# A change to a kernel

A Trainium2 kernel in raw Bass. Each change is traced through the code before it is run; then its result is given, and at the end why.

## The kernel

This version passes the check below. Parts that the changes do not touch are left out, as marked.

~~~python
from contextlib import ExitStack
import concourse.bass as bass
from concourse import mybir
fp32 = mybir.dt.float32
bf16 = mybir.dt.bfloat16
u32 = mybir.dt.uint32
ALU = mybir.AluOpType
ACT = mybir.ActivationFunctionType
AX = mybir.AxisListType
P = 128
B, C = 16, 256
NG, GB = 4, 4
GT = GB * P
# ... lines 14 to 17 left out
NE, EH = 8, 352
NH = -(-EH // P)
CAP = B * P // NE
SLOTS = NE * CAP
# ... lines 22 to 25 left out
    return min(P, n - i * P)
class Chain:
    def __init__(self, eng, sem, start=0):
        self.eng, self.sem, self.start, self.n = eng, sem, start, 0
    def do(self, ins):
        ins.then_inc(self.sem, 1)
        self.n += 1
        return self.n
    def wait(self, n=None):
        self.eng.wait_ge(self.sem, self.start + (self.n if n is None else n))
def flamingo_kernel(nc, x, ctx, mask, g_xattn, g_ffn, time_decay, time_first, gate_wT, up_wT, down_wT,
                    gate_s, up_s, down_s, wqT, bq, wkT, bk, wvT, bv, Wg, W1, W3, W2, sw1, sw3, sw2, out):
    stack_scr = nc.dram_tensor("stack_scr", [2, 6, P, T], bf16).ap()
# ... lines 39 to 46 stand in the diff
    with ExitStack() as keep:
        def sb(name, shape, dt=fp32, where=keep):
            return where.enter_context(nc.sbuf_tensor(name, shape, dt))
        def sem(name, where=keep):
            return where.enter_context(nc.semaphore(name))
        psum = keep.enter_context(nc.psum_tensor("psum", [P, 8 * 512], fp32))
        bank = [psum[:, i * 512:(i + 1) * 512] for i in range(8)]
        X = sb("X", [P, B, C])
        ident = sb("ident", [P, P])
        tg = sb("tg", [P, 4])
        neghalf = sb("neghalf", [P, GB])
        stats = sb("stats", [P, GB, 6])
        mv = sb("mv", [P, GB, 2])
        veps = sb("veps", [P, GB])
        rstd = sb("rstd", [P, GB])
        wsh1 = sb("wsh1", [P, 2, EH])
        wsh3 = sb("wsh3", [P, 2, EH])
        wsh2 = sb("wsh2", [P, NH, C])
        wgt = sb("wgt", [P, 2, 32])
        wq = sb("wq", [P, P])
        wk = sb("wk", [P, P])
        wv = sb("wv", [P, P])
# ... lines 69 to 81 stand in the diff
        stats4 = sb("stats4", [P, B, 6])
        mv4 = sb("mv4", [P, B, 2])
        veps4 = sb("veps4", [P, B])
        rstd4 = sb("rstd4", [P, B])
        m_ln = sem("m_ln")
        m_var = sem("m_var")
        m_rstd = sem("m_rstd")
        m_z4 = sem("m_z4")
# ... lines 90 to 98 stand in the diff
            ch.wait(last)
            alone(ch.eng)
            for i in range(n):
                last = ch.do(ch.eng.bn_aggr(mv[:, i, :], stats[:, i, :]))
            ch.wait()
            return ch.eng.tensor_scalar(veps[:, 0:n], mv[:, 0:n, 1], EPS, None, ALU.add)
        def layer_norm_steps(ch, src, dst, n, s_var, s_rstd, nth):
            layer_norm_stats(ch, src, n).then_inc(s_var, 1)
            ch.eng.wait_ge(s_rstd, nth)
            for i in range(n):
                last = ch.eng.tensor_scalar(dst(i), src(i), mv[:, i, 0:1], rstd[:, i:i + 1],
                                            ALU.subtract, ALU.mult)
                if i < n - 1:
# ... lines 112 to 114 left out
        def power_step(eng, n, s_var, s_rstd, nth):
            eng.wait_ge(s_var, nth)
            eng.tensor_tensor(rstd[:, 0:n], veps[:, 0:n], neghalf[:, 0:n], ALU.pow).then_inc(s_rstd, 1)
        def dve_statistics(ch, g):
            tiles = range(GB * g, GB * (g + 1))
            for t in tiles:
                ch.do(ch.eng.bn_stats(stats4[:, t, :], X[:, t, :]))
            ch.wait()
            for t in tiles:
                ch.do(ch.eng.bn_aggr(mv4[:, t, :], stats4[:, t, :]))
            ch.wait()
            ch.eng.tensor_scalar(veps4[:, GB * g:GB * (g + 1)], mv4[:, GB * g:GB * (g + 1), 1], EPS, None, ALU.add)\
                .then_inc(m_var, 1)
# ... lines 128 to 134 stand in the diff
            pool.wait_ge(m_var, g + 1)
            pool.tensor_tensor(rstd4[:, GB * g:GB * (g + 1)], veps4[:, GB * g:GB * (g + 1)], neghalf[:, :],
                               ALU.pow).then_inc(m_rstd, 1)
        def pe_turn4(pe, g, h, to):
            pe.wait_ge(m_z4, g + 1)
            if g > 0:
                pe.wait_ge(m_zt, 2 * g + h - 1)
            for b in range(GB):
                last = pe.transpose(to[:, b * P:(b + 1) * P], Z4[:, GB * g + b, h * P:(h + 1) * P], ident[:])
            last.then_inc(m_z4T, 1)
        def dve_turn4(dve, g, h, to):
            dve.wait_ge(m_z4T, 2 * g + h + 1)
            dve.tensor_copy(ZT4[:, h, GT * g:GT * (g + 1)], to).then_inc(m_zt, 1)
        with ExitStack() as part:
            wkv = part.enter_context(ExitStack())
            def sbp(name, shape, dt=fp32):
                return sb(name, shape, dt, part)
            def sbw(name, shape, dt=fp32):
                return sb(name, shape, dt, wkv)
            def semp(name):
                return sem(name, part)
            at_one = []
            def primed(name):
                at_one.append(semp(name))
                return at_one[-1]
            hgs = sbp("hgs", [P, NI])
            hgu = sbp("hgu", [P, NI])
            HP = sbp("HP", [P, 8, GT])
            CV = sbw("CV", [P, GB, C])
            dsb = sbw("dsb", [P, C])
# ... lines 165 to 174 left out
            DEC = sbw("DEC", [P, 2, GT])
# ... lines 176 to 179 left out
            Z1 = sbw("Z1", [P, GB, C])
# ... lines 181 to 184 left out
            SA = sbw("SA", [P, 2, GT])
            SB = sbw("SB", [P, 2, GT])
            NUM = sbw("NUM", [P, 2, GT])
            DEN = sbw("DEN", [P, 2, GT])
            Y = sbw("Y", [P, 2, GT])
# ... lines 190 to 201 left out
            s_zero = semp("s_zero")
# ... lines 203 to 208 left out
            s_vT = primed("s_vT")
# ... lines 210 to 223 left out
            s_h = primed("s_h")
            s_dn = primed("s_dn")
            s_x2 = primed("s_x2")
# ... lines 227 to 257 left out
            def dve_scans(dve, g, h):
                n = 2 * g + h
                flat = lambda t: t[:, h, :, :].rearrange("p b t -> p (b t)")
                dve.tensor_tensor_scan(out=SB[:, h, :], data0=DEC[:, h, :], data1=flat(EA), initial=0.0,
                                       op0=ALU.mult, op1=ALU.add).then_inc(s_scan, 1)
                dve.wait_ge(s_pab, 2 * n + 1)
                dve.tensor_tensor_scan(out=SA[:, h, :], data0=DEC[:, h, :], data1=flat(PA), initial=0.0,
                                       op0=ALU.mult, op1=ALU.add).then_inc(s_scan, 1)
            def pool_sums(pool, g, h):
                n = 2 * g + h
                flat = lambda t: t[:, h, :, :].rearrange("p b t -> p (b t)")
                pool.wait_ge(s_scan, 2 * n + 1)
                pool.tensor_tensor(DEN[:, h, :], SB[:, h, :], flat(EB), ALU.add).then_inc(s_den, 1)
                pool.wait_ge(s_scan, 2 * n + 2)
                pool.tensor_tensor(NUM[:, h, :], SA[:, h, :], flat(PB), ALU.add).then_inc(s_num, 1)
# ... lines 273 to 281 left out
            def pe_wkv_out(pe, g):
                pe.wait_ge(s_y, 2 * g + 2)
                for k in range(2):
                    for b in range(2):
                        for h in range(2):
                            i = 2 * k + b
                            last = pe.transpose(WB[k][:, b * C + h * P:b * C + (h + 1) * P],
                                                Y[:, h, i * P:(i + 1) * P], ident[:])
                    last.then_inc(s_yT, 1)
            def dve_x1(dve, g):
                for k in range(2):
                    dve.wait_ge(s_yT, 2 * g + k + 1)
                    xs = X[:, bass.ds(GB * g + 2 * k, 2), :].rearrange("p b c -> p (b c)")
                    dve.scalar_tensor_tensor(out=xs, in0=WB[k][:, :], scalar=tg[:, 0:1], in1=xs,
                                             op0=ALU.mult, op1=ALU.add).then_inc(s_x1, 1)
            CH1 = 2 * LN_STEPS(GB) + NI
            xt_tile = lambda g: (lambda i: X[:, bass.ds(GB * g + i, 1), :].rearrange("p b c -> p (b c)"))
# ... lines 299 to 303 left out
            def dve_ln2(dve, ch, g):
                dve.wait_ge(s_x1, 2 * g + 2)
                dve.wait_ge(s_z2T, 2 * g)
                alone(dve)
# ... lines 308 to 337 left out
            def dve_h1(dve, ch, g, i):
                m = width(i, INTER)
                dve.wait_ge(s_th, NI * g + i + 1)
                ch.do(dve.scalar_tensor_tensor(out=H1[0:m, i % 2, :], in0=TH[0:m, i % 2, :], scalar=1.0,
                                               in1=bank[2 * (i % 2)][0:m, :], op0=ALU.add, op1=ALU.mult))
            def dve_h(dve, ch, g, i):
# ... lines 344 to 346 left out
                ch.wait()
# ... lines 348 to 350 left out
            def pe_down(pe, g, t, DB, between=None):
# ... lines 352 to 354 left out
                for i in range(NI):
                    m = width(i, INTER)
                    last = pe.matmul(DB[t // 2][:, (t % 2) * C:(t % 2 + 1) * C], HP[0:m, i, t * P:(t + 1) * P],
# ... lines 358 to 362 left out
            def dve_x2(dve, g, DB, ks=(0, 1)):
                for k in ks:
                    dve.wait_ge(s_dn, 1 + 2 * g + k + 1)
                    xs = X[:, bass.ds(GB * g + 2 * k, 2), :].rearrange("p b c -> p (b c)")
                    dve.scalar_tensor_tensor(out=xs, in0=DB[k][:, :], scalar=tg[:, 2:3], in1=xs,
                                             op0=ALU.mult, op1=ALU.add).then_inc(s_x2, 1)
            N_SMALL, N_ROWS, N_ZERO = 13, 9, SLOTS // P // 2
            with nc.Block() as block:
                @block.sync
                def _(sp):
                    for primed_sem in at_one:
                        sp.sem_inc(primed_sem, 1)
                    def load_x(g):
                        sp.dma_start(X[:, bass.ds(GB * g, GB), :], xt[:, bass.ds(GB * g, GB), :]).then_inc(s_x, 16)
                    def load_ctx(g):
                        sp.dma_start(CV[:, :, :], ct[:, bass.ds(GB * g, GB), :]).then_inc(s_c, 16)
# ... lines 379 to 401 left out
                    for dst, src in ((wk[:], wkT), (wv[:], wvT),
                                     (wgt[:, :, 0:NE], Wg.rearrange("(h p) e -> p h e", p=P)),
# ... lines 404 to 408 left out
                    with sp.Fori(1, NG) as g:
                        sp.wait_ge(s_vT, 1 + 2 * g)
                        load_x(g)
                        load_ctx(g)
                    sp.wait_ge(s_mp, 1)
                    every = lambda part, n: mparts[:, part[0], part[1], :].unsqueeze(1).broadcast_to([B, n, T])
                    rows = [(qrow_scr[:, 0:3, :], every((0, 0), 3)), (qrow_scr[:, 3:5, :], every((0, 1), 2)),
                            (qrow_scr[:, 5:6, :], every((0, 2), 1)), (qrow_scr[:, 6:9, :], mparts[:, 1, :, :]),
                            (qrow_scr[:, 9:12, :].rearrange("b r t -> b (r t)"), zeros[0:B, 0:3 * T // 2].bitcast(bf16)),
                            (krow_scr[:, 0:3, :], mparts[:, 2, :, :]), (krow_scr[:, 3:5, :], mparts[:, 2, 0:2, :]),
                            (krow_scr[:, 5:6, :], every((2, 0), 1)), (krow_scr[0, 6:12, :], onesb[:])]
                    assert len(rows) == N_ROWS
                    for dst, src in rows:
                        sp.dma_start(dst, src).then_inc(s_mst, 16)
# ... lines 423 to 430 stand in the diff
                    act.activation(tg[:], gates[:], ACT.Tanh).then_inc(s_act0, 1)
                    act.activation(tdx[:], td[:], ACT.Exp).then_inc(s_act0, 1)
                    act.wait_ge(s_act0, 2)
                    act.activation(decay[:], tdx[:], ACT.Exp, scale=-1.0).then_inc(s_act0, 1)
                    act.wait_ge(s_dv0, 2)
                    act.wait_ge(s_pool0, 5)
                    act_exps(act, 0, 0)
                    act_exps(act, 0, 1)
                    act.wait_ge(s_dv0, 4)
                    with act.Fori(0, NG - 1) as g:
                        act_zt(act, g)
                        for i in range(NI):
# ... lines 443 to 447 left out
                def _(pool):
# ... lines 449 to 455 left out
                    pool.memset(zeros[:], 0.0).then_inc(s_pool0, 1)
# ... lines 457 to 467 left out
                    with pool.Fori(0, NG - 1) as g:
# ... lines 469 to 475 left out
                def _(pe):
# ... lines 477 to 485 left out
                    with pe.Fori(0, NG - 1) as g:
# ... lines 487 to 498 left out
                def _(dve):
                    ch = Chain(dve, s_dvech)
                    dve.wait_ge(s_mask, 16)
                    for j, (mul, add) in enumerate(((-NEG, 0.0), (NEG, -NEG), (-1.0, 1.0))):
                        ch.do(dve.tensor_scalar(mtmp[:, j, :], mrow[:], mul, add, ALU.mult, ALU.add))
                    def mask_part(r):
                        ch.wait()
# ... lines 506 to 510 left out
                        ch.wait()
# ... lines 512 to 528 left out
                    ch.wait()
# ... lines 530 to 541 left out
                    dve.tensor_tensor(dw[:, 0:NI - 1, :], dw[:, 0:NI - 1, :],
                                      dsb[:, :].unsqueeze(1).broadcast_to([P, NI - 1, C]), ALU.mult).then_inc(s_dv0, 1)
# ... lines 544 to 547 left out
                    with dve.Fori(0, NG - 1) as g:
# ... lines 549 to 562 left out
                    after_wkv.append(before + CH1 * (NG - 1))
                    dve.wait_ge(s_x2, 1 + 2 * (NG - 1))
            wkv.close()
            with ExitStack() as att:
                def sbp(name, shape, dt=fp32):
                    return sb(name, shape, dt, att)
                def semp(name):
                    return sem(name, att)
# ... lines 571 to 625 left out
                def xb(b):
                    return X[:, bass.ds(b, 1), :].rearrange("p b c -> p (b c)")
# ... lines 628 to 693 left out
                def dve_stats(dve, ch, b, step):
                    if step == 0:
                        ch.do(dve.bn_stats(stats[:, 0, :], xb(b)))
                    elif step == 1:
                        ch.wait()
                        alone(dve)
                        ch.do(dve.bn_aggr(mv[:, 0, :], stats[:, 0, :]))
                    else:
                        ch.wait()
                        dve.tensor_scalar(veps[:, 0:1], mv[:, 0:1, 1], EPS, None, ALU.add).then_inc(a_var, 1)
# ... lines 704 to 710 left out
                def dve_vf(dve, b):
# ... lines 712 to 714 left out
                    dve.tensor_tensor(VF[:, :, :], MISC[:, 0:T].rearrange("p (s c) -> p s c", s=2),
                                      bvb[:, :].unsqueeze(1).broadcast_to([P, 2, P]), ALU.add).then_inc(a_vf, 1)
                def dve_reduce(dve, g, k, h, SBK=SBK):
# ... lines 718 to 721 left out
                    dve.tensor_reduce(MX[:, par, h, :], SBK[h % 2][:, :].rearrange("p (a s) -> p a s", a=2),
                                      axis=AX.X, op=ALU.max).then_inc(a_red, 1)
# ... lines 724 to 732 left out
                def dve_factors(dve, ch, b):
                    ch.wait()
                    for tt in range(2):
                        rd = RD[:, tt, :, :].rearrange("p j i -> p (j i)")
                        ch.do(dve.tensor_scalar(rd, rd, maskT[:, tt, bass.ds(b, 1)], tg[:, 1:2], ALU.mult, ALU.mult))
                def dve_y(dve, ch, b):
                    ch.wait()
# ... lines 740 to 749 left out
                def dve_x3(dve, b):
                    dve.wait_ge(a_yo, b + 1)
                    dve.tensor_tensor(xb(b), xb(b), MISC[:, 0:T], ALU.add).then_inc(a_x3, 1)
# ... lines 753 to 792 left out
                def pool_vp(pool, g, k):
# ... lines 794 to 797 left out
                    for st in range(2):
                        for i in range(4):
# ... lines 800 to 802 left out
                            last = pool.tensor_tensor(dst, src, maskT[:, st, bass.ds(b, 1)].unsqueeze(2)
                                                      .broadcast_to([P, 4, 8]), ALU.mult)
                    last.then_inc(a_vp, 1)
                def pool_np(pool, pch, b):
# ... lines 807 to 809 left out
                    nil = zeros[0:2 * HEADS, 0:P]
                    for r in range(2):
                        if r > 0:
                            pch.wait()
                        pch.do(pool.tensor_tensor(NP[:, r, :], NM[:], nil, ALU.add))
                        pch.wait()
# ... lines 816 to 821 left out
                def sp_ctx(sp, g, k):
                    sp.dma_start(CX[:, k, :], ctx[bass.ds(GB * g + k, 1), :, :].rearrange("b p c -> (b p) c")).then_inc(a_cx[k], 16)
                    sp.dma_start(MB[:, k, :], mask[bass.ds(GB * g + k, 1), :].broadcast_to([P, T])).then_inc(a_cx[k], 16)
                def sp_rows(sp, g, k):
                    b = GB * g + k
                    if later(b - 2):
                        sp.wait_ge(a_s, HEADS * (b - 1) + 1)
                        alone(sp)
                    rows = lambda scr_, n: scr_[bass.ds(b, 1), 0:n, :].rearrange("b r t -> (b r) t").unsqueeze(1)\
# ... lines 831 to 833 left out
                def sp_store(sp, g, k):
                    b = GB * g + k
                    sp.wait_ge(a_rest, 2 * b + 2)
                    alone(sp)
# ... lines 838 to 841 left out
                def sp_fill(sp, g, k):
                    sp.wait_ge(a_scr, 16 * (GB * g + k + 1))
                    alone(sp)
# ... lines 845 to 850 left out
                def sp_max_store(sp, g, k):
                    b = GB * g + k
                    sp.wait_ge(a_np, b + 1)
                    alone(sp)
                    sp.dma_start(max_scr[k % 2].rearrange("r p c -> p r c"), NP[:, :, :]).then_inc(a_mscr, 16)
                def sp_max_fill(sp, g, k):
                    sp.wait_ge(a_mscr, 16 * (GB * g + k + 1))
                    alone(sp)
# ... lines 859 to 864 left out
                def turns(eng, slot, start, group):
# ... lines 866 to 872 left out
                    with eng.Fori(0, NG - 1) as g:
# ... lines 874 to 876 left out
                    ch = group(NG - 1)
                    for k in range(GB):
                        turn(ch, NG - 1, k)
                PRO = [bank[4], bank[5]]
                DB = [bank[2], bank[3]]
                G3 = NG - 1
                LN4, TURN4 = 3, 9
                def zero(eng, stacked, k):
                    eng.memset(stacked[:, k, :, :].rearrange("p h t -> p (h t)").bitcast(fp32), 0.0).then_inc(a_zero[k], 1)
                with nc.Block() as block:
                    @block.sync
                    def _(sp):
# ... lines 889 to 902 left out
                        def sp_batch(g, k, last):
                            if not last:
                                sp.wait_ge(a_vps, GB * g + k + 1)
                                alone(sp)
# ... lines 907 to 916 left out
                        with sp.Fori(0, NG - 1) as g:
                            for k in range(GB):
                                sp_batch(g, k, False)
                        for k in range(GB):
                            sp_batch(NG - 1, k, True)
                    @block.scalar
                    def _(act):
# ... lines 924 to 936 left out
                        act.wait_ge(s_dn, 1 + 2 * NG)
# ... lines 938 to 951 left out
                    def _(pool):
# ... lines 953 to 955 left out
                        for b in range(AHEAD_V):
# ... lines 957 to 959 left out
                            if b == 0:
                                pch.do(pool.memset(VP[:, :, :, :, :], 0.0))
                                pch.wait()
# ... lines 963 to 966 left out
                                pch.wait()
# ... lines 968 to 989 left out
                    def _(pe):
# ... lines 991 to 1031 left out
                        pe.wait_ge(s_x2, 1 + 2 * NG)
# ... lines 1033 to 1134 left out
        with ExitStack() as part:
            def sbp(name, shape, dt=fp32):
                return sb(name, shape, dt, part)
            def semp(name):
                return sem(name, part)
            at_one = []
            def primed(name):
                at_one.append(semp(name))
                return at_one[-1]
            LT = sbp("LT", [P, GT])
            L = sbp("L", [P, B, NE])
            LX = sbp("LX", [P, B, NE])
# ... lines 1147 to 1149 left out
            rev = sbp("rev", [P, B, NE], mybir.dt.int32)
            revf = sbp("revf", [P, B, NE])
            tok = sbp("tok", [P, B], mybir.dt.int32)
            tokf = sbp("tokf", [P, B])
            key = sbp("key", [P, B, NE])
            kmax = sbp("kmax", [P, B])
            OH = sbp("OH", [P, B, NE])
            OHB = sbp("OHB", [P, NE, B], bf16)
            tri = sbp("tri", [P, P], bf16)
            ones = sbp("ones", [P, P], bf16)
            carry = sbp("carry", [P, NE, B])
            INC = sbp("INC", [P, NE, B])
            TOT = sbp("TOT", [P, NE, B])
            POS = sbp("POS", [P, NE, B])
            pos = sbp("pos", [P, B])
# ... lines 1165 to 1179 stand in the diff
            GT_ = sbp("GT_", [P, B, C])
            m_pool = semp("m_pool")
            m_dve = semp("m_dve")
            m_lg = semp("m_lg")
            m_lt = semp("m_lt")
            m_lb = semp("m_lb")
            m_lx = semp("m_lx")
            m_ex = semp("m_ex")
            m_oh = semp("m_oh")
            m_cum = semp("m_cum")
            m_flat = semp("m_flat")
            m_scat = semp("m_scat")
            m_gu = semp("m_gu")
            m_th = semp("m_th")
            m_h = semp("m_h")
            m_dn = primed("m_dn")
            m_xs = primed("m_xs")
            e_w = [semp(f"e_w{s}") for s in range(2)]
            e_xd = [semp(f"e_xd{s}") for s in range(2)]
            e_xT = semp("e_xT")
            e_xt = semp("e_xt")
            e_gu = semp("e_gu")
            e_th = semp("e_th")
# ... lines 1203 to 1209 stand in the diff
            flat2 = lambda t: t[:, :, :].rearrange("p a b -> p (a b)")
            with nc.Block() as block:
                @block.sync
                def _(sp):
                    for primed_sem in at_one:
                        sp.sem_inc(primed_sem, 1)
                    def load_w13(e, s):
                        for dst, src in ((WE1[:, s, :, :], W1), (WE3[:, s, :, :], W3)):
                            sp.dma_start(dst, src[bass.ds(e, 1), :, :].rearrange("e (h p) i -> p (e h) i", p=P))\
                              .then_inc(e_w[s], 16)
                    def load_w2(e, s):
                        sp.dma_start(WE2[:, s, 0:2, :], W2[bass.ds(e, 1), 0:2 * P, :]
                                     .rearrange("e (i p) c -> p (e i) c", p=P)).then_inc(e_w[s], 16)
                        sp.dma_start(WE2[0:EH - 2 * P, s, 2, :], W2[bass.ds(e, 1), 2 * P:EH, :]
                                     .rearrange("e p c -> (e p) c")).then_inc(e_w[s], 16)
                    def load_tokens(e, s):
                        sp.dma_start(XD[:, s, :, :], dispatched[bass.ds(CAP * e, CAP), :]
                                     .rearrange("(a p) c -> p a c", p=P)).then_inc(e_xd[s], 16)
                    for s in range(2):
                        load_w13(s, s)
                        load_w2(s, s)
# ... lines 1231 to 1259 stand in the diff
                    pool.memset(carry[:, :, 1:B], 1.0).then_inc(m_pool, 1)
                    pool.iota(rev[:], pattern=[[0, B], [-1, NE]], base=NE, channel_multiplier=0).then_inc(m_pool, 1)
                    pool.iota(tok[:], pattern=[[P, B]], base=SLOTS, channel_multiplier=1).then_inc(m_pool, 1)
                    pool.wait_ge(m_pool, 6)
                    pool.tensor_copy(revf[:], rev[:]).then_inc(m_pool, 1)
                    pool.tensor_copy(tokf[:], tok[:]).then_inc(m_pool, 1)
                    pool.affine_select(out=tri[:], in_=tri[:], compare_op=ALU.is_gt, fill=0.0, base=0,
# ... lines 1267 to 1282 stand in the diff
                        m = width(i, EH)
                        act.wait_ge(m_gu, NH * g + i + 1)
                        if not first:
                            act.wait_ge(m_h, NH * (g - 1) + i + 1)
                        act.activation(TH[0:m, i, :], bank[2 * i][0:m, :], ACT.Tanh, scale=0.5).then_inc(m_th, 1)
                    tanh_shared(0, 0, first=True)
                    tanh_shared(0, 1, first=True)
                    act.wait_ge(m_lg, 1)
                    act.activation(LT[:], bank[6], ACT.Copy).then_inc(m_lt, 1)
                    act.wait_ge(m_lx, 1)
                    act.activation(flat2(LX), flat2(LX), ACT.Exp).then_inc(m_ex, 1)
                    tanh_shared(0, 2, first=True)
                    with act.Fori(1, NG) as g:
                        for i in range(NH):
                            tanh_shared(g, i)
                    def turn_tokens(e, s):
                        act.wait_ge(e_xT, e + 1)
                        act.activation(XT[:, s, :, :].rearrange("p h t -> p (h t)"), bank[4], ACT.Copy).then_inc(e_xt, 1)
                    def tanh_expert(e, i, first=False):
                        m = width(i, EH)
                        act.wait_ge(e_gu, NH * e + i + 1)
                        if not first:
                            act.wait_ge(e_h, NH * (e - 1) + i + 1)
                        act.activation(TH[0:m, i, 0:CAP], bank[i][0:m, 0:CAP], ACT.Tanh, scale=0.5).then_inc(e_th, 1)
# ... lines 1307 to 1313 stand in the diff
                    for i in range(NH):
                        tanh_expert(0, i, first=True)
                    turn_tokens(1, 1)
                    def step(e2, s, last=False):
                        e = 2 * e2 + s
                        tanh_expert(e + 1, 0)
                        result(e2, s)
                        tanh_expert(e + 1, 1)
                        if not last:
                            turn_tokens(e + 2, s)
                        tanh_expert(e + 1, 2)
                    with act.Fori(0, NE // 2 - 1) as e2:
                        for s in range(2):
                            step(e2, s)
                    step(NE // 2 - 1, 0, last=True)
                    result(NE // 2 - 1, 1)
                @block.tensor
                def _(pe):
                    def gu_shared(g, i, side, first=False):
# ... lines 1333 to 1335 left out
                        for h in range(2):
                            last = pe.matmul(bank[2 * i + side][0:m, :], (wsh1, wsh3)[side][:, h, i * P:i * P + m],
                                             ZT4[:, h, bass.ds(GT * g, GT)], start=(h == 0), stop=(h == 1))
                        if side == 1:
                            last.then_inc(m_gu, 1)
                    def down_shared(g):
                        pe.wait_ge(m_h, NH * g + NH)
                        pe.wait_ge(m_xs, 1 + 2 * g)
                        for k in range(2):
                            for b in range(2):
                                t = 2 * k + b
                                for i in range(NH):
                                    m = width(i, EH)
                                    last = pe.matmul(bank[6 + k][:, b * C:(b + 1) * C], HS[0:m, i, t * P:(t + 1) * P],
# ... lines 1350 to 1353 left out
                    for h in range(2):
                        pe_turn4(pe, NG - 1, h, bank[6 + h])
                    for side in range(2):
                        gu_shared(0, 1, side, first=True)
                    pe.wait_ge(m_zt, 2 * NG)
                    for h in range(2):
                        for g in range(NG):
                            last = pe.matmul(bank[6][32 * g:32 * g + 32, :], wgt[:, h, :], ZT4[:, h, GT * g:GT * (g + 1)],
# ... lines 1362 to 1370 left out
                    pe.wait_ge(m_pool, 9)
                    pe.matmul(bank[6][:, 0:NE * B], tri[:], flat2(OHB), start=True, stop=True)
                    pe.matmul(bank[6][:, NE * B:2 * NE * B], ones[:], flat2(OHB), start=True, stop=True).then_inc(m_cum, 1)
                    with pe.Fori(0, NG - 1) as g:
                        for side in range(2):
                            gu_shared(g + 1, 0, side)
                        pe.wait_ge(m_flat, 1)
# ... lines 1378 to 1381 left out
                    down_shared(NG - 1)
                    def turn_tokens(e2, s):
                        e = 2 * e2 + s
                        pe.wait_ge(e_xd[s], 16 * (e2 + 1))
                        if not isinstance(e, int) or e > 0:
                            pe.wait_ge(e_xt, e)
                        for h in range(2):
                            for a in range(2):
                                last = pe.transpose(bank[4][:, h * CAP + a * P:h * CAP + (a + 1) * P],
                                                    XD[:, s, a, h * P:(h + 1) * P], ident[:])
                        last.then_inc(e_xT, 1)
                    def gu_expert(e2, s, i, first=False):
                        e = 2 * e2 + s
                        m = width(i, EH)
                        if i == 0:
                            pe.wait_ge(e_xt, e + 1)
                            pe.wait_ge(e_w[s], 64 * (e2 + 1))
                        if not first:
                            pe.wait_ge(e_h, NH * (e - 1) + i + 1)
                        for w, lo in ((WE1, 0), (WE3, CAP)):
                            for h in range(2):
                                last = pe.matmul(bank[i][0:m, lo:lo + CAP], w[:, s, h, i * P:i * P + m],
                                                 XT[:, s, h, :], start=(h == 0), stop=(h == 1))
                        last.then_inc(e_gu, 1)
                    def down_expert(e, s):
                        pe.wait_ge(e_h, NH * e + NH)
                        pe.wait_ge(e_oe, 1 + e)
                        for a in range(2):
                            for i in range(NH):
                                m = width(i, EH)
                                last = pe.matmul(bank[6][:, a * C:(a + 1) * C], HE[0:m, i, a * P:(a + 1) * P],
# ... lines 1413 to 1418 left out
                    pe.wait_ge(m_xs, 1 + 2 * NG)
                    def step(e2, s, last=False):
                        e = 2 * e2 + s
                        ahead = (e2 + (s + 1) // 2, (s + 1) % 2)
# ... lines 1423 to 1425 left out
                        if not last:
                            turn_tokens(e2 + 1, s)
                        gu_expert(*ahead, 2)
                    with pe.Fori(0, NE // 2 - 1) as e2:
                        for s in range(2):
                            step(e2, s)
                    step(NE // 2 - 1, 0, last=True)
                    down_expert(NE - 1, 1)
                @block.vector
                def _(dve):
                    ch = Chain(dve, m_dve)
                    def hidden_shared(ch, g, i):
                        m = width(i, EH)
                        dve.wait_ge(m_th, NH * g + i + 1)
                        ch.do(dve.scalar_tensor_tensor(out=H1[0:m, i, :], in0=TH[0:m, i, :], scalar=1.0,
                                                       in1=bank[2 * i][0:m, :], op0=ALU.add, op1=ALU.mult))
                        ch.wait()
                        dve.scalar_tensor_tensor(out=HS[0:m, i, :], in0=H1[0:m, i, :], scalar=0.5,
                                                 in1=bank[2 * i + 1][0:m, :], op0=ALU.mult, op1=ALU.mult).then_inc(m_h, 1)
                    dve_statistics(Chain(dve, m_ln, (NG - 1) * 2 * GB), NG - 1)
                    dve_normalise(dve, NG - 1)
                    hidden_shared(ch, 0, 0)
# ... lines 1448 to 1453 stand in the diff
                                          bank[7].rearrange("p (b g c) -> p b g c", b=GB, g=NG)[:, :, :, 0:NE]))
                    ch.wait()
                    ch.do(dve.tensor_reduce(mxl[:], L[:], axis=AX.X, op=ALU.max))
                    ch.wait()
                    dve.tensor_tensor(LX[:], L[:], over_e(mxl), ALU.subtract).then_inc(m_lx, 1)
                    ch.do(dve.tensor_tensor(key[:], L[:], over_e(mxl), ALU.is_equal))
                    ch.wait()
                    dve.wait_ge(m_pool, 9)
                    ch.do(dve.tensor_tensor(key[:], key[:], revf[:], ALU.mult))
                    ch.wait()
                    ch.do(dve.tensor_reduce(kmax[:], key[:], axis=AX.X, op=ALU.max))
                    ch.wait()
                    ch.do(dve.tensor_tensor(OH[:], key[:], over_e(kmax), ALU.is_equal))
                    ch.wait()
                    dve.tensor_copy(OHB[:].rearrange("p e b -> p b e"), OH[:]).then_inc(m_oh, 1)
                    dve.wait_ge(m_ex, 1)
                    ch.do(dve.tensor_reduce(sml[:], LX[:], axis=AX.X, op=ALU.add))
                    ch.wait()
                    ch.do(dve.reciprocal(gate[:], sml[:]))
                    dve.wait_ge(m_cum, 1)
                    ch.do(dve.tensor_copy(flat2(TOT), bank[6][:, NE * B:2 * NE * B]))
                    ch.wait()
                    ch.do(dve.tensor_tensor_scan(out=flat2(INC), data0=flat2(carry), data1=flat2(TOT), initial=0.0,
                                                 op0=ALU.mult, op1=ALU.add))
                    ch.wait()
                    ch.do(dve.tensor_tensor(flat2(POS), flat2(INC), flat2(TOT), ALU.subtract))
                    ch.wait()
                    ch.do(dve.tensor_tensor(flat2(POS), flat2(POS), bank[6][:, 0:NE * B], ALU.add))
                    ch.wait()
                    ch.do(dve.tensor_tensor(key[:], OH[:], POS[:].rearrange("p e b -> p b e"), ALU.mult))
                    ch.wait()
                    ch.do(dve.tensor_reduce(pos[:], key[:], axis=AX.X, op=ALU.add))
                    ch.wait()
                    ch.do(dve.tensor_scalar(keepm[:], pos[:], float(CAP), None, ALU.is_lt))
                    ch.do(dve.tensor_scalar(flat[:], kmax[:], -float(CAP), float(SLOTS), ALU.mult, ALU.add))
                    ch.wait()
                    ch.do(dve.tensor_tensor(flat[:], flat[:], pos[:], ALU.add))
                    ch.wait()
                    ch.do(dve.tensor_tensor(flat[:], flat[:], tokf[:], ALU.subtract))
                    ch.wait()
                    ch.do(dve.tensor_tensor(flat[:], flat[:], keepm[:], ALU.mult))
                    ch.wait()
# ... lines 1496 to 1504 stand in the diff
                    def add_shared(g):
                        for k in range(2):
                            dve.wait_ge(m_dn, 1 + 2 * g + k + 1)
                            xs = X[:, bass.ds(GB * g + 2 * k, 2), :].rearrange("p b c -> p (b c)")
                            dve.scalar_tensor_tensor(out=xs, in0=bank[6 + k], scalar=tg[:, 3:4], in1=xs,
                                                     op0=ALU.mult, op1=ALU.add).then_inc(m_xs, 1)
                    hidden_shared(ch, 0, 2)
                    before = ch.n
                    with dve.Fori(0, NG - 1) as g:
                        ch = Chain(dve, m_dve, before + NH * g)
                        add_shared(g)
                        for i in range(NH):
                            hidden_shared(ch, g + 1, i)
                    add_shared(NG - 1)
                    before += NH * (NG - 1)
                    def hidden_expert(ch, e, i):
                        m = width(i, EH)
                        dve.wait_ge(e_th, NH * e + i + 1)
                        ch.do(dve.scalar_tensor_tensor(out=H1[0:m, i, 0:CAP], in0=TH[0:m, i, 0:CAP], scalar=1.0,
                                                       in1=bank[i][0:m, 0:CAP], op0=ALU.add, op1=ALU.mult))
                        if i == 0:
                            dve.wait_ge(e_dn, 1 + e)
                        ch.wait()
                        dve.scalar_tensor_tensor(out=HE[0:m, i, :], in0=H1[0:m, i, 0:CAP], scalar=0.5,
                                                 in1=bank[i][0:m, CAP:2 * CAP], op0=ALU.mult, op1=ALU.mult).then_inc(e_h, 1)
# ... lines 1530 to 1539 stand in the diff
                                                 op0=ALU.mult, op1=ALU.add).then_inc(m_out, 1)
def kernel(**inputs):
    import numpy as _np
    import concourse.bacc as _bacc
    from concourse import mybir as _mybir
    from concourse.bass_utils import run_bass_kernel_spmd as _run
    a = {k: _np.asarray(v) for k, v in inputs.items()}
    column = lambda v: v.reshape(-1, P).T
    by_dim = _np.arange(P).reshape(HEADS, HD).T.reshape(-1)
    laid = {
        "x": a["x"], "ctx": a["ctx_2048"], "mask": a["mask_Bx1x2048_fk1"].reshape(B, T),
        "g_xattn": a["g_xattn"], "g_ffn": a["g_ffn"],
        "time_decay": column(a["L0_xattn_time_decay"]), "time_first": column(a["L0_xattn_time_first"]),
        "gate_wT": a["L0_ffn_gate_w"].T, "up_wT": a["L0_ffn_up_w"].T, "down_wT": a["L0_ffn_down_w"].T,
        "gate_s": a["L0_ffn_gate_s"], "up_s": a["L0_ffn_up_s"], "down_s": a["L0_ffn_down_s"],
# ... lines 1555 to 1562 left out
    for name, v in laid.items():
        arrays[f"in_{name}"] = _np.ascontiguousarray(v)
        args.append(nc.dram_tensor(f"in_{name}", v.shape, _mybir.dt.from_np(v.dtype), kind="ExternalInput").ap())
    args.append(nc.dram_tensor("out_x", (B, P, C), fp32, kind="ExternalOutput").ap())
# ... lines 1567 to 1569 left out
~~~

## The check

Each version is built for the chip and then run in the instruction-level simulator with its race detector on. The run must end, and the outputs must be finite and agree with the reference within bounds. A version can fail by a data race, a semaphore race, a deadlock, NaN or inf, wrong values, a read of memory that it has not written, or a refusal by the build. The simulator fills memory that was never written with NaN and refuses most reads of bytes that still belong to an earlier tile.

## Change 1, to the kernel above

~~~diff
--- before.py
+++ after.py
@@ -39,8 +39,8 @@
     max_scr = nc.dram_tensor("max_scr", [2, 3, 2 * HEADS, P], bf16).ap()
     qrow_scr = nc.dram_tensor("qrow_scr", [B, 12, T], bf16).ap()
     krow_scr = nc.dram_tensor("krow_scr", [B, 12, T], bf16).ap()
-    dispatched = nc.dram_tensor("dispatched", [SLOTS + B * P, C], fp32).ap()
-    expert_out = nc.dram_tensor("expert_out", [SLOTS, C], fp32).ap()
+    dispatched = nc.dram_tensor("dispatched", [SLOTS + B * P, C + 1], fp32).ap()
+    combined = nc.dram_tensor("combined", [1 + B * P, C], fp32).ap()
     xt = x.rearrange("b p c -> p b c")
     ct = ctx.rearrange("b p c -> p b c")
     ot = out.rearrange("b p c -> p b c")
@@ -69,13 +69,13 @@
         bqk = sb("bqk", [P, 2])
         bvb = sb("bvb", [P, P])
         maskT = sb("maskT", [P, 2, B])
-        zeros = sb("zeros", [P, 2 * C])
+        zeros = sb("zeros", [P, 2 * (C + 1)])
         space_w = sb("space_w", [P, 4 * INTER + NI * C])
         space_a = sb("space_a", [P, 4, 2 * GT])
         gw = space_w[:, 0:2 * INTER].rearrange("p (h i) -> p h i", h=2)
         uw = space_w[:, 2 * INTER:4 * INTER].rearrange("p (h i) -> p h i", h=2)
         dw = space_w[:, 4 * INTER:].rearrange("p (i c) -> p i c", c=C)
-        Z4 = space_w[:, 0:B * C].rearrange("p (b c) -> p b c", c=C)
+        Z4 = space_w[:, 0:B * (C + 1)].rearrange("p (b c) -> p b c", c=C + 1)
         Z2 = space_a[:, 0, :].rearrange("p (b c) -> p b c", b=GB)
         ZT, TH, H1 = (space_a[:, i, :].rearrange("p (h t) -> p h t", h=2) for i in (1, 2, 3))
         ZT4 = space_a[:, :, :].rearrange("p a t -> p (a t)").rearrange("p (h t) -> p h t", h=2)
@@ -90,9 +90,9 @@
         m_z4T = sem("m_z4T")
         m_zt = sem("m_zt")
         s_late = sem("s_late")
-        s_alone = {e: sem(f"s_alone_{e}") for e in ("sp", "dve", "pe")}
+        s_alone = {e: sem(f"s_alone_{e}") for e in ("sp", "dve", "pe", "pool")}
         def alone(eng):
-            eng.sem_inc(s_alone[{nc.sync: "sp", nc.vector: "dve", nc.tensor: "pe"}[eng]], 1)
+            eng.sem_inc(s_alone[{nc.sync: "sp", nc.vector: "dve", nc.tensor: "pe", nc.gpsimd: "pool"}[eng]], 1)
         def layer_norm_stats(ch, src, n):
             for i in range(n):
                 last = ch.do(ch.eng.bn_stats(stats[:, i, :], src(i)))
@@ -128,7 +128,7 @@
         def dve_normalise(dve, g):
             dve.wait_ge(m_rstd, g + 1)
             for t in range(GB * g, GB * (g + 1)):
-                last = dve.tensor_scalar(Z4[:, t, :], X[:, t, :], mv4[:, t, 0:1], rstd4[:, t:t + 1],
+                last = dve.tensor_scalar(Z4[:, t, 0:C], X[:, t, :], mv4[:, t, 0:1], rstd4[:, t:t + 1],
                                          ALU.subtract, ALU.mult)
             last.then_inc(m_z4, 1)
         def pool_power4(pool, g):
@@ -423,8 +423,11 @@
                     dz = dispatched[0:SLOTS, :].rearrange("(p a b) c -> a p (b c)", p=P, b=2)
                     for a in range(N_ZERO):
                         sp.dma_start(dz[a], zeros[:, :]).then_inc(s_zero, 16)
+                    cz = combined[1:, :].rearrange("(p a b) c -> a p (b c)", p=P, b=2)
+                    for a in range(N_ZERO):
+                        sp.dma_start(cz[a], zeros[:, 0:2 * C]).then_inc(s_zero, 16)
                     sp.wait_ge(s_mst, 16 * N_ROWS)
-                    sp.wait_ge(s_zero, 16 * N_ZERO)
+                    sp.wait_ge(s_zero, 2 * 16 * N_ZERO)
                 @block.scalar
                 def _(act):
                     act.wait_ge(s_ld, 16 * N_SMALL)
@@ -1165,15 +1168,14 @@
             keepm = sbp("keepm", [P, B])
             flat = sbp("flat", [P, B])
             flat_u = sbp("flat_u", [P, B], u32)
-            from_u = sbp("from_u", [P, B], u32)
-            fromf = sbp("fromf", [P, B])
             TH = sbp("THs", [P, NH, GT])
             H1 = sbp("H1s", [P, NH, GT])
             HS = sbp("HS", [P, NH, GT])
             WE1 = sbp("WE1", [P, 2, 2, EH])
             WE3 = sbp("WE3", [P, 2, 2, EH])
             WE2 = sbp("WE2", [P, 2, NH, C])
-            XD = sbp("XD", [P, 2, 2, C])
+            XD = sbp("XD", [P, 2, 2, C + 1])
+            to_u = sbp("to_u", [P, 2, 2], u32)
             XT = sbp("XT", [P, 2, 2, CAP])
             HE = sbp("HE", [P, NH, CAP])
             OE = sbp("OE", [P, 2, 2, C])
@@ -1203,7 +1205,9 @@
             e_h = semp("e_h")
             e_dn = primed("e_dn")
             e_oe = primed("e_oe")
-            e_st = [primed(f"e_st{s}") for s in range(2)]
+            e_sc = [semp(f"e_sc{s}") for s in range(2)]
+            e_done = semp("e_done")
+            m_id = semp("m_id")
             m_gath = [semp(f"m_gath{g}") for g in range(NG)]
             m_out = semp("m_out")
             m_stored = semp("m_stored")
@@ -1231,29 +1235,30 @@
                     sp.wait_ge(m_scat, 16 * B)
                     for s in range(2):
                         load_tokens(s, s)
-                    def store(e2, s):
-                        e = 2 * e2 + s
-                        sp.wait_ge(e_oe, 1 + e + 1)
-                        sp.dma_start(expert_out[bass.ds(CAP * e, CAP), :].rearrange("(a p) c -> p a c", p=P),
-                                     OE[:, s, :, :]).then_inc(e_st[s], 16)
                     with sp.Fori(0, NE // 2 - 1) as e2:
                         for s in range(2):
                             e = 2 * e2 + s
                             sp.wait_ge(e_xT, e + 1)
+                            sp.wait_ge(m_id, 1 + e + 1)
+                            alone(sp)
                             load_tokens(e + 2, s)
                             sp.wait_ge(e_gu, NH * e + NH)
                             load_w13(e + 2, s)
                             sp.wait_ge(e_dn, 1 + e + 1)
                             load_w2(e + 2, s)
-                            store(e2, s)
                     for s in range(2):
-                        store(NE // 2 - 1, s)
+                        sp.wait_ge(e_sc[s], 2 * 16 * (NE // 2))
+                    for g in range(NG):
+                        sp.dma_start(GT_[:, GB * g:GB * (g + 1), :],
+                                     combined[1 + GT * g:1 + GT * (g + 1), :].rearrange("(b p) c -> p b c", p=P))\
+                          .then_inc(m_gath[g], 16)
                     for g in range(NG):
                         sp.wait_ge(m_out, GB * g + GB)
                         sp.dma_start(ot[:, GB * g:GB * (g + 1), :], X[:, GB * g:GB * (g + 1), :]).then_inc(m_stored, 16)
                     sp.wait_ge(m_stored, 16 * NG)
                 @block.gpsimd
                 def _(pool):
+                    pool.sem_inc(e_done, 2)
                     pool.memset(ones[:], 1.0).then_inc(m_pool, 1)
                     pool.memset(tri[:], 1.0).then_inc(m_pool, 1)
                     pool.memset(carry[:, :, 0:1], 0.0).then_inc(m_pool, 1)
@@ -1267,16 +1272,19 @@
                                        pattern=[[1, P]], channel_multiplier=-1).then_inc(m_pool, 1)
                     pool_power4(pool, NG - 1)
                     pool.wait_ge(m_flat, 1)
+                    pool.wait_ge(m_id, 1)
                     for t in range(B):
                         pool.indirect_dma_start(out=dispatched, out_offset=bass.IndirectOffsetOnAxis(ap=flat_u[:, t:t + 1], axis=0),
                                                 in_=Z4[:, t, :], in_offset=None).then_inc(m_scat, 16)
-                    pool.wait_ge(m_flat, 3)
-                    for s in range(2):
-                        pool.wait_ge(e_st[s], 1 + 16 * (NE // 2))
-                    for t in range(B):
-                        pool.indirect_dma_start(out=GT_[:, t, :], out_offset=None, in_=expert_out,
-                                                in_offset=bass.IndirectOffsetOnAxis(ap=from_u[:, t:t + 1], axis=0))\
-                            .then_inc(m_gath[t // GB], 16)
+                    with pool.Fori(0, NE // 2) as e2:
+                        for s in range(2):
+                            pool.wait_ge(e_oe, 1 + 2 * e2 + s + 1)
+                            alone(pool)
+                            for a in range(2):
+                                pool.indirect_dma_start(out=combined, out_offset=bass.IndirectOffsetOnAxis(ap=to_u[:, s, a:a + 1], axis=0),
+                                                        in_=OE[:, s, a, :], in_offset=None).then_inc(e_sc[s], 16)
+                            pool.wait_ge(e_sc[s], 2 * 16 * (e2 + 1))
+                            pool.sem_inc(e_done, 1)
                 @block.scalar
                 def _(act):
                     def tanh_shared(g, i, first=False):
@@ -1307,7 +1315,7 @@
                     def result(e2, s):
                         e = 2 * e2 + s
                         act.wait_ge(e_dn, 1 + e + 1)
-                        act.wait_ge(e_st[s], 1 + 16 * e2)
+                        act.wait_ge(e_done, e + 1)
                         act.activation(OE[:, s, :, :].rearrange("p a c -> p (a c)"), bank[6], ACT.Copy).then_inc(e_oe, 1)
                     act.wait_ge(m_h, NH * NG)
                     turn_tokens(0, 0)
@@ -1448,6 +1456,8 @@
                     for h in range(2):
                         dve_turn4(dve, NG - 1, h, bank[6 + h])
                     hidden_shared(ch, 0, 1)
+                    dve.wait_ge(m_pool, 9)
+                    dve.tensor_scalar(Z4[:, :, C], tokf[:], float(1 - SLOTS), None, ALU.add).then_inc(m_id, 1)
                     over_e = lambda v: v[:, :].unsqueeze(2).broadcast_to([P, B, NE])
                     dve.wait_ge(m_lb, 1)
                     ch.do(dve.tensor_copy(L[:, :, :].rearrange("p (g b) e -> p b g e", g=NG),
@@ -1496,9 +1506,6 @@
                     ch.do(dve.tensor_tensor(flat[:], flat[:], tokf[:], ALU.add))
                     ch.wait()
                     dve.tensor_copy(flat_u[:], flat[:]).then_inc(m_flat, 1)
-                    ch.do(dve.tensor_scalar(fromf[:], flat[:], float(SLOTS - 1), None, ALU.min))
-                    ch.wait()
-                    dve.tensor_copy(from_u[:], fromf[:]).then_inc(m_flat, 1)
                     ch.do(dve.tensor_tensor(gate[:], gate[:], keepm[:], ALU.mult))
                     ch.wait()
                     dve.tensor_scalar(gate[:], gate[:], tg[:, 3:4], None, ALU.mult).then_inc(m_flat, 1)
@@ -1530,10 +1537,13 @@
                     with dve.Fori(0, NE // 2) as e2:
                         ch = Chain(dve, m_dve, before + 2 * NH * e2)
                         for s in range(2):
+                            dve.wait_ge(e_xd[s], 16 * (e2 + 1))
+                            dve.wait_ge(e_done, 2 * e2 + s + 1)
+                            dve.tensor_copy(to_u[:, s, :], XD[:, s, :, C]).then_inc(m_id, 1)
                             for i in range(NH):
                                 hidden_expert(ch, 2 * e2 + s, i)
                     dve.wait_ge(m_xs, 1 + 2 * NG)
-                    dve.wait_ge(m_flat, 3)
+                    dve.wait_ge(m_flat, 2)
                     for t in range(B):
                         dve.wait_ge(m_gath[t // GB], 16 * GB)
                         dve.scalar_tensor_tensor(out=X[:, t, :], in0=GT_[:, t, :], scalar=gate[:, t:t + 1], in1=X[:, t, :],
~~~

### Trace

1. The diff, hunk by hunk.
- DRAM: `dispatched` rows grow to C+1 = 257; `expert_out` [SLOTS, C] becomes `combined` [1 + B*P, C].
- `zeros` grows to 514 columns; `Z4` is [16, 257] over `space_w`.
- `s_alone` and `alone` gain `pool`.
- `dve_normalise` writes `Z4[:, t, 0:C]`.
- SP zero-fills `combined[1:]` as well; the `s_zero` wait doubles.
- `from_u` and `fromf` go; `XD` gets 257 columns; `to_u` is new.
- `e_st` goes; `e_sc[2]`, `e_done` and `m_id` come.
- SP: `store` goes, an `m_id` wait comes, and four loads of `GT_` increment `m_gath[g]`.
- Pool: priming of `e_done`, an `m_id` wait, and a scatter loop over experts in place of 16 gathers.
- ACT `result` waits on `e_done`.
- DVE: an id column in `Z4`, removal of `fromf`/`from_u`, `to_u` copies, and `m_flat` wait 2. The `m_gath` wait in the output loop is context.

2. Sizes. CAP = 16*128/8 = 256 and SLOTS = 2048. `N_ZERO` = 2048/128/2 = 8. `dz[a]` is [128, 2*257 = 514], matching `zeros[:, :]`. `combined[1:]` has 2048 rows, so `cz[a]` is [128, 512], matching `zeros[:, 0:2*C]`. Sixteen DMAs of 16 give 256 = `2 * 16 * N_ZERO`. `zeros` is filled whole by `pool.memset(zeros[:], 0.0)`. These close.

3. Does `Z4` still fit? It needs 16*257 = 4112 of `4 * INTER + NI * C` elements. INTER stands in left-out lines, so this cannot be formed. Tile growth is a few bytes against the removal of two [P, 16] tiles, so no sum is needed.

4. Who writes column C? `dve.tensor_scalar(Z4[:, :, C], tokf[:], float(1 - SLOTS), ...)` follows `dve.wait_ge(m_pool, 9)`. Pool's increments are six set-up instructions, `revf`, `tokf`, then `affine_select`, making 9, so `tokf` is written. Since `tokf` = 2048 + p + 128t, the id is 1 + p + 128t, from 1 to 2048, exact in fp32. Pool waits `m_id` 1 before scattering `Z4[:, t, :]`. The PE transposes read only columns 0 to 255. Can the new wait block? Pool reaches `m_pool` 9 before `pool_power4`, with no wait on later DVE work. Closed.

5. Ids back from `dispatched`. `load_tokens` puts slot a*128+p in `XD[p, s, a, :]`. `to_u[:, s, a]` is copied from `XD[:, s, :, C]` after `e_xd[s]` reaches 16*(e2+1). `OE[:, s, a, :]` holds the same slots. Unfilled slots keep the zero fill, hence id 0 and row 0 of `combined`, which no load reads. Dropped tokens leave a zero row in `combined`, and their gate is multiplied by `keepm`. Values agree.

6. `e_done` by hand. Pool primes it to 2.
- For e = 0, DVE waits 1 and ACT waits 1; both pass.
- For e = 2, both wait 3, which needs expert 0's scatter done, releasing `to_u[:, 0]` and `OE[:, 0]`.
- For e = 7, the wait is 8, which needs experts 0 to 5 done.

Does this make a cycle? Scatter e-2 needs `result(e-2)`, which needs `down_expert(e-2)` and DVE's hidden work for e-2. All of that precedes `to_u` for e in DVE order. ACT's `result(e)` likewise depends on an older expert. No cycle here.

7. `to_u` before the scatter. Pool waits `e_oe` ≥ e+2. That follows ACT's `result(e)`, which follows PE's `e_dn`, itself after `e_h` from DVE instructions later than the copy. The Trainium skill's PSUM page states that the VectorE queue is strict FIFO, and the copy's own `m_id` increment also guards `XD`: SP waits `m_id` ≥ e+2, meaning the id column plus copies 0 to e, before reloading. Closed.

8. Scatter pairs. Both a = 0 and a = 1 are issued before the wait on `e_sc[s]` of 32*(e2+1). If one expert has fewer than 128 tokens, both write row 0 of `combined`. The Trainium skill's DMA page says two DMAs through one engine are not ordered, so this is an unordered write pair on a row nobody reads. It depends on the routing, and whether the detector sees indirect rows is not shown. It stays possible, not certain. Across experts, the pool wait orders the scatters.

9. Counts after the removals. `m_flat` is incremented by `flat_u` and by the final gate scaling, 2 in all; `dve.wait_ge(m_flat, 2)` fits. `ch.n` drops by one through the removed `ch.do`, and `before` is taken from `ch.n`, so the chain stays consistent. SP's end waits on `e_sc[s]` are 2*16*4 = 128, equal to eight DMAs of 16 per s. All scatters precede the loads of `combined`.

10. The loads into `GT_`. For each g, one `sp.dma_start(GT_[:, GB * g:GB * (g + 1), :], ...)` carries `.then_inc(m_gath[g], 16)`. Rows 1 + 512g onward, rearranged `(b p) c -> p b c`, give token 128t+p in tile t, so the data is right. How high does `m_gath[0]` go? The removed pool loop issued one gather per t with `.then_inc(m_gath[t // GB], 16)`: four per group, 64 in total. The new code issues one DMA per group: 16.

11. The reader is `dve.wait_ge(m_gath[t // GB], 16 * GB)`, a context line left unchanged. For t = 0 it asks `m_gath[0]` ≥ 64. No remaining printed line increments `m_gath`, and its count stops at 16. DVE stays at this wait for ever. `m_out` is then never incremented, so SP stays at `sp.wait_ge(m_out, GB * g + GB)` with g = 0, which asks 4. `X` is not stored. The Trainium skill's DMA page gives 16 as the whole completion increment, so a single DMA with `then_inc(..., 16)` cannot yield 64.

12. Weighing. The unmet `m_gath` wait holds on every schedule and every input. The row-0 write pair comes earlier but depends on routing and on the detector. The other new handshakes close. The forecast is a hang at the first `m_gath` wait in DVE's output loop.

Verdict before the run: it deadlocks (chance of passing: 3 in 100).

### Result

The version deadlocked.

~~~text
DeadlockException: Deadlock detected!
simulate(): machine quiescent with 17 timeline(s) still parked — deadlock:
  core 0 I-4568: parked on SemWait { wait: SyncWait { sync_type: semaphore, id: 231, ant_name: Some("m_out"), wait_mode: sem_ge_imm, wait_value: Some(4), wait_reg: None }, receive_overhead_ns: 0 }
  core 0 I-5343: parked on SemWait { wait: SyncWait { sync_type: semaphore, id: 227, ant_name: Some("m_gath0"), wait_mode: sem_ge_imm, wait_value: Some(64), wait_reg: None }, receive_overhead_ns: 7 }
  core 0 I-5380: parked on SemWait { wait: SyncWait { sync_type: semaphore, id: 97, ant_name: Some("barrier_Pool_Activation_PE_DVE_SP_release"), wait_mode: sem_ge_imm, wait_value: Some(1), wait_reg: None }, receive_overhead_ns: 4 }
[cut]
~~~

## Trying a fix

Steps 10 and 11 found it: I-5343 waits for `m_gath0` at 64, and I-4568 waits for `m_out` at 4 behind it. One load per group now gives 16, so the reader's count must be 16; the gathers should stay removed.

~~~diff
--- before.py
+++ after.py
@@ -1546,5 +1546,5 @@
                     dve.wait_ge(m_flat, 2)
                     for t in range(B):
-                        dve.wait_ge(m_gath[t // GB], 16 * GB)
+                        dve.wait_ge(m_gath[t // GB], 16)
                         dve.scalar_tensor_tensor(out=X[:, t, :], in0=GT_[:, t, :], scalar=gate[:, t:t + 1], in1=X[:, t, :],
                                                  op0=ALU.mult, op1=ALU.add).then_inc(m_out, 1)
~~~

Each `m_gath[g]` receives one completion of 16, so the wait covers all four tiles of its group; DVE then raises `m_out` to 16 and SP stores `X`. The patch adds no space or semaphore. What remains is what the hang hid: the final values, and the unordered writes to row 0 of `combined`. The scatters precede the loads, and the run reported a deadlock, not a race, so that risk looks small. Chance of passing: 86 in 100.

The patched version passed the check.

The run confirms that the reader's count was the fault; the patched version was not run on a chip. The patch cures it and gives up nothing. Four loads per group, one per tile, would also have restored 64.

The forecast lists the writes to row 0 under "what the hang hid". They were not hidden: SP stood at `m_out`, past its `e_sc` waits for 128, so every scatter had already completed.

## Why change 1 failed

A wait for at least a count can pass only if the increments on its semaphore add up to at least that count. The totals come from the code: each DMA here with `.then_inc(..., 16)` adds 16 in all. Before the change, `16 * GB` matched the GB gathers of each group. A chip would hang at the same wait (not run).

The trace in hindsight. The forecast was right and by the real cause; steps 10 and 11 decided it and hold. Recounted: `m_pool` 6 + 3 = 9, `e_done` 2 + 6 = 8 for expert 7, `e_sc` 2 * 16 * 4 = 128, zero fill 16 * 16 = 256.

Step 3 left the size of `space_w` open because INTER is not printed; the build got past it. Its reason for leaving out the sum of the tiles is wrong for `zeros`: `zeros` is held through every part, while `from_u` and `fromf` stood only in the last, so their removal frees nothing in the earlier parts. Step 8's possible pair of unordered writes to row 0 of `combined` stands in the patched version too. Step 8 leaves out that one scatter with several empty slots also names row 0 more than once; no load reads that row, so neither case changes the output. Its pass settles the check for those inputs, not the chip.

To carry over. When a change alters how many instructions increment a semaphore, or by how much, as when several DMAs are merged into one, recount what the semaphore can reach and compare it with every wait on it, including waits in lines the change leaves untouched.
